# A change to a kernel

A Trainium2 kernel in raw Bass. Each change is traced through the code before it is run; then its result is given, and at the end why.

## The kernel

This version passes the check below. Parts that the changes do not touch are left out, as marked.

~~~python
from contextlib import ExitStack
import numpy as np
import concourse.bass as bass
from concourse import mybir
F32 = mybir.dt.float32
F32R = mybir.dt.float32r
I32 = mybir.dt.int32
U32 = mybir.dt.uint32
ALU = mybir.AluOpType
ACT = mybir.ActivationFunctionType
AX = mybir.AxisListType.X
P = 128
B, S, D = 16, 64, 512
NT = B * S // P
DC = D // P
N = B * S
HALF = N // 2
EPS = 1e-5
NEG = -1e9
H0, WIN = 8, 16
HD0 = S // H0
PADL = WIN // 2
KW = D + WIN - 1
# ... lines 24 to 29 left out
M3 = 4
INTER, BLK, RANK = 1792, 32, 16
# ... lines 32 to 52 left out
    at, cols = {}, 0
    for name, a in parts.items():
        at[name] = (cols, cols + a.shape[1])
# ... lines 56 to 63 left out
def lay_out(i):
# ... lines 65 to 71 left out
    def rows(v):
# ... lines 73 to 97 left out
    inter = f["L3_xattn_interference"].reshape(DC, 4, 1, M3, M3)
    inter = np.broadcast_to(inter, (DC, 4, P // 16, M3, M3)).reshape(DC, P, M3).transpose(1, 0, 2).reshape(P, -1)
    a["small3"] = np.concatenate([f[f"L3_xattn_b{n}"].reshape(DC, P).T for n in "qkv"]
                                 + [inter, rows(f["L3_xattn_amp"]), rows(f["L3_xattn_bo"])], 1)
# ... lines 102 to 109 left out
X, XT, CT, C, CONST = 0, 4096, 8192, 12288, 16384
CONST_AT = constants()[1]
NCONST = (max(b for _, b in CONST_AT.values()) + 7) // 8 * 8
SMALL = CONST + NCONST
R = (SMALL + 1024 + 7) // 8 * 8
WORDS = 53200
# ... lines 116 to 122 stand in the diff
        self.sem, self.base, self.total = sem, base, total
    def __call__(self, n):
        assert n > 0
        return self.sem, self.base + n
class Machine:
    def __init__(self, nc, ctx, dram, out):
        self.nc, self.ctx, self.dram, self.out = nc, ctx, dram, out
        self.at = (nc.sbuf_base + 31) // 32 * 32
        self.A = self.buf("arena", 0, R)
        self.plain, self.split, self.words = None, None, 0
        self.bank = ctx.enter_context(nc.psum_tensor("banks", [P, 8, 512], F32))
        self.spare, self.fresh = [], 156
        self.vector_self, self.vector_own = self.sem("vector_self"), 0
        self.half_set, self.var_done, self.rstd_done, self.xn_done = (
            self.sem(n) for n in ("half_set", "var_done", "rstd_done", "xn_done"))
        self.turned, self.xt_done = self.sem("turned"), self.sem("xt_done")
    def sem(self, name, total=None):
        if self.fresh:
            self.fresh -= 1
            s = Sem(self.ctx.enter_context(self.nc.semaphore(name)), 0, total)
        else:
            old = self.spare.pop(0)
            s = Sem(old.sem, old.base + old.total, total)
        if total:
            self.spare.append(s)
        return s
    def buf(self, name, at, words, dtype=F32):
        assert at + words <= WORDS and at % 8 == 0
        return self.nc.alloc_sbuf_tensor_at(name, [P, words], dtype, offset=self.at + 4 * at)
    def use(self, name, words, split=0):
# ... lines 153 to 155 left out
    def f(self, at, n, *shape):
        if at < R:
            t = self.A[:, at:at + n]
        elif at < R + self.words:
            t = self.plain[:, at - R:at - R + n]
        else:
            return self.r(at, n, *shape).bitcast(F32)
        return shaped(t, shape)
# ... lines 164 to 167 left out
    def const(self, name):
        lo, hi = CONST_AT[name]
        return self.A[:, CONST + lo:CONST + hi]
    def load(self, sp, to, src, sem, part=P):
        sp.dma_start(self.f(to, src.shape[-1])[0:part, :], src).then_inc(sem.sem, 16)
    def own(self, v, ins):
        ins.then_inc(self.vector_self.sem, 1)
        self.vector_own += 1
        v.wait_ge(*self.vector_self(self.vector_own))
    def moments(self, v, norm, t):
        f = self.f
        self.own(v, v.bn_stats(f(STAT + 6 * t, 6), f(X + t * D, D)))
        ins = v.bn_aggr(f(MEAN + 2 * t, 2), f(STAT + 6 * t, 6))
        if t % 4 == 3:
            self.own(v, ins)
            var = f(MEAN + 2 * (t - 3), 8, 4, 2)[:, :, 1]
            v.tensor_scalar(f(RSTD + t - 3, 4), var, EPS, None, ALU.add).then_inc(self.var_done.sem, 1)
# ... lines 185 to 189 left out
    def rsqrt_half(self, g, norm, h):
        f = self.f
        g.wait_ge(*self.var_done(2 * norm + h + 1))
        g.tensor_tensor(f(RSTD + 4 * h, 4), f(RSTD + 4 * h, 4), f(HALVES, 4), ALU.pow).then_inc(self.rstd_done.sem, 1)
    def scale(self, v, norm, xn):
        f = self.f
        for t in range(NT):
            if t % 4 == 0:
                v.wait_ge(*self.rstd_done(2 * norm + t // 4 + 1))
            v.tensor_scalar(f(xn + t * D, D), f(X + t * D, D), f(MEAN + 2 * t, 1), f(RSTD + t, 1), ALU.subtract,
                            ALU.mult).then_inc(self.xn_done.sem, 1)
def mm(pe, dst, lhsT, rhs, k=0, n=1):
    return pe.matmul(dst, lhsT=lhsT, rhs=rhs, start=(k == 0), stop=(k == n - 1))
def mm3(pe, dst, lhsT, rhs, k, n):
    for x, (i, j) in enumerate(((0, 0), (0, 1), (1, 0))):
        s = pe.matmul(dst, lhsT=lhsT[i], rhs=rhs[j], start=(k == 0 and x == 0), stop=(k == n - 1 and x == 2))
    return s
def stay_busy(m, pe, b, n):
    for _ in range(n):
        mm(pe, m.bank[:, b, 0:256], m.const("ident"), m.A[:, CONST:CONST + 256])
def turn4(m, pe, b, src):
    for c in range(DC):
        s = pe.transpose(m.bank[:, b, c * P:(c + 1) * P], src[:, c * P:(c + 1) * P], m.const("ident"))
    return s
def spread(t, count, step, n):
    return bass.AP(t.tensor, t.offset, [list(t.ap[0]), [step, count], [1, n]])
def attn0(m):
    f, A, bank, dram = m.f, m.A, m.bank, m.dram
    m.use("window", 2 * NT * KW + (1 + WIN) * D, 2 * WIN * D)
    K0, V0 = R, R + NT * KW
# ... lines 220 to 241 stand in the diff
    for what, t in todo:
        if what == "k" and t < 5:
            place[what, t] = t
        elif what == "q" and t in Q_BANK:
# ... lines 246 to 248 left out
    cuts = [slice(c * P, (c + 1) * P) for c in range(4)]
    scale0 = HD0 ** -0.5
    bias0 = f(W0 + 4 * P, 4)
    dots = f(DOTS, WIN * D, WIN, D)
    hi, lo = m.r(ATT, WIN * D, WIN, D), m.r(ATT + WIN * D, WIN * D, WIN, D)
    def over_w(at, cut):
        return f(at, D)[:, cut].unsqueeze(1).broadcast_to([P, WIN, P])
    def sync(sp):
        m.load(sp, W0, dram["w0"], w0_in)
# ... lines 258 to 262 left out
    def tensor(pe):
        pe.wait_ge(*w0_in(16))
        for n, (what, t) in enumerate(todo):
# ... lines 266 to 273 left out
            mm(pe, bank[:, b, :], f(W0 + "qkv".index(what) * P, P),
               f((XT if what == "q" else C) + t * D, D)).then_inc(proj_mm.sem, 1)
        pe.wait_ge(*const_in(16))
        pe.wait_ge(*proj_out(24))
        at = CONST + CONST_AT["selw"][0] + P - 16
        begun = set()
        for w in range(WIN):
            if w >= 3:
                pe.wait_ge(*max_done(w - 2))
            for t in TURN:
# ... lines 284 to 288 left out
                second = (w, t // 2) in begun
                begun.add((w, t // 2))
                pe.matmul(bank[t // 2 * 32:t // 2 * 32 + 32, 5 + w % 3, :], lhsT=sel, rhs=f(PROD + t * D, D),
                          start=not second, stop=second).then_inc(dots_mm.sem, 1)
# ... lines 293 to 320 stand in the diff
                to_out((n - 5) // 2)
        to_out(30)
        to_out(31)
    def vector(v):
        def scale(t):
            if t % 4 == 0:
                v.wait_ge(*m.rstd_done(t // 4 + 1))
            v.tensor_scalar(f(XT + t * D, D), f(X + t * D, D), f(MEAN + 2 * t, 1), f(RSTD + t, 1), ALU.subtract,
                            ALU.mult).then_inc(m.xn_done.sem, 1)
        def top(w):
# ... lines 331 to 335 left out
            v.tensor_tensor(f(TOP, D), bank[:, 5 + w % 3, :], f(TOP, D), ALU.max).then_inc(max_done.sem, 1)
        v.wait_ge(*x_in[0](16))
        for t in range(4):
            m.moments(v, 0, t)
# ... lines 340 to 343 left out
        for t in range(5, NT):
            m.moments(v, 0, t)
        for t in range(4, NT):
            scale(t)
        v.wait_ge(*pads_set(4))
        for w in range(WIN):
            for i, ts in enumerate(ON_V):
# ... lines 351 to 356 left out
                v.tensor_tensor(spread(f(PROD + t * D, D), n, step * D, D), bank[:, Q_BANK[t]:Q_BANK[t] + n, :],
                                spread(f(K0 + t * KW + w, D), n, step * KW, D), ALU.mult).then_inc(prod_v.sem, 1)
                if i == 1 and w:
                    top(w - 1)
        top(WIN - 1)
# ... lines 362 to 399 stand in the diff
        for at in (K0, V0):
            kv = f(at, NT * KW, NT, KW)
            g.memset(kv[:, :, 0:PADL], 0.0).then_inc(pads_set.sem, 1)
            g.memset(kv[:, :, PADL + D:KW], 0.0).then_inc(pads_set.sem, 1)
        g.memset(f(TOP, D), -3e38).then_inc(pads_set.sem, 1)
        m.rsqrt(g, 0)
        g.wait_ge(*pads_set(4))
        for w in range(WIN):
            for t in ON_G:
                if w == 0:
                    g.wait_ge(*proj_out(todo.index(("q", t)) + 1))
                else:
# ... lines 412 to 424 stand in the diff
            act.wait_ge(*proj_mm(n + 1))
            b = bank[:, place[what, t], :]
            if what == "q":
                to = b if t in Q_BANK else f(XT + t * D, D)
            else:
                to = f((K0 if what == "k" else V0) + t * KW + PADL, D)
            j = "qkv".index(what)
            act.activation(to, b, ACT.Identity, bias=bias0[:, j:j + 1]).then_inc(proj_out.sem, 1)
        for w in range(WIN):
            act.wait_ge(*dots_mm(NT * (w + 1)))
            act.activation(f(DOTS + w * D, D), bank[:, 5 + w % 3, :], ACT.Copy).then_inc(dots_out.sem, 1)
        act.activation(seltr[:, :], f(CONST + CONST_AT["selt"][0], NT * P), ACT.Copy).then_inc(selt_done.sem, 1)
        for c, cut in enumerate(cuts):
# ... lines 438 to 444 stand in the diff
def gate_rows(m, act, mm_sem, mm_at, out_sem, to):
    for h in range(2):
        act.wait_ge(*mm_sem(mm_at + h + 1))
        act.activation(m.f(to + h * HALF, HALF)[0:E0, :], m.bank[0:E0, 4 + h, :], ACT.Copy).then_inc(out_sem.sem, 1)
def gate_turn(m, pe, rows_done, turned, to):
    pe.wait_ge(*rows_done(2))
    for t in range(NT):
        s = pe.transpose(m.bank[:, 7, t * E0:(t + 1) * E0], m.f(to + t * P, P)[0:E0, :], m.const("ident")[0:E0, 0:E0])
    s.then_inc(turned.sem, 1)
def ffn0(m):
    f, r, A, bank, dram = m.f, m.r, m.A, m.bank, m.dram
    LOT = DC * D
    XN, WREP = R, R + 4096
    GATE = R + 4096 + 128
    LOG = GATE + 32
    TOP8, IDX, TMP = LOG + 64, LOG + 128, LOG + 192
    STAGED = R + 6144
    XTS = R + 12288
# ... lines 463 to 468 left out
    ghi, glo, gate_mm, rows_done, gate_turned = (
        m.sem(f"ffn0_{n}", k) for n, k in (("ghi", 1), ("glo", 1), ("gate_mm", 2), ("rows", 2), ("gturned", 1)))
# ... lines 471 to 487 left out
    def tensor(pe):
# ... lines 489 to 496 left out
        for h in range(2):
            for c in range(DC):
                gs = [r(GS + x * 32 + c * E0, E0) for x in (0, 1)]
                s = mm3(pe, bank[0:E0, 4 + h, :], gs, [x[:, c, h * HALF:(h + 1) * HALF] for x in xs], c, DC)
            s.then_inc(gate_mm.sem, 1)
        gate_turn(m, pe, rows_done, gate_turned, XN)
        for e in range(E0):
            pe.wait_ge(*elo(e + 1))
            for t in range(NT):
                if e:
                    pe.wait_ge(*x_done((e - 1) * NT + t + 1))
                elif t == 7:
                    pe.wait_ge(*wrep_done(1))
                for c in range(DC):
                    s = mm3(pe, bank[:, t, :], [x[:, c, t * P:(t + 1) * P] for x in xs], es(e, c), c, DC)
# ... lines 512 to 517 stand in the diff
            v.tensor_tensor(xs[1][:, :, t * P:(t + 1) * P], bank[:, t % 4, :].rearrange("p (c n) -> p c n", c=DC),
                            xs[0][:, :, t * P:(t + 1) * P].bitcast(F32), ALU.subtract).then_inc(xlo.sem, 1)
        v.wait_ge(*ghi(1))
        v.tensor_tensor(r(GS + 32, 32), f(GATE, 32), r(GS, 32).bitcast(F32), ALU.subtract).then_inc(glo.sem, 1)
        v.wait_ge(*gate_turned(1))
# ... lines 523 to 530 left out
        v.tensor_tensor(f(TMP, NT), top[:, :, 1], top[:, :, 0], ALU.subtract).then_inc(gap_done.sem, 1)
        v.wait_ge(*frac_done(1))
        m.own(v, v.tensor_scalar(f(TMP + 8, NT), f(TMP, NT), 1.0, None, ALU.add))
        m.own(v, v.reciprocal(f(TMP + 8, NT), f(TMP + 8, NT)))
# ... lines 535 to 542 left out
        v.tensor_tensor(f(WREP, 64, E0, NT), pick[0], pick[1], ALU.add).then_inc(wrep_done.sem, 1)
        v.wait_ge(*wrep_done(1))
        for e in range(E0):
            for t in range(NT):
                v.wait_ge(*expert_mm(e * NT + t + 1))
                x = f(X + t * D, D)
                v.scalar_tensor_tensor(x, bank[:, t, :], f(WREP + e * NT + t, 1), x, ALU.mult, ALU.add).then_inc(x_done.sem, 1)
# ... lines 550 to 573 left out
    def pool(g):
        g.wait_ge(*start)
        for e in range(E0):
            g.wait_ge(*ehi(e + 1))
            g.tensor_tensor(r(EXS + e % 2 * 2 * LOT + LOT, LOT), f(STAGED + e % 3 * LOT, LOT),
                            r(EXS + e % 2 * 2 * LOT, LOT).bitcast(F32), ALU.subtract).then_inc(elo.sem, 1)
# ... lines 580 to 587 left out
def attn1(m):
    f, A, bank, dram = m.f, m.A, m.bank, m.dram
    XN, KE, KV, KET = R, R + 4096, R + 8192, R + 24576
# ... lines 591 to 616 left out
    def tensor(pe):
# ... lines 618 to 642 left out
        def widen(t):
# ... lines 644 to 646 left out
            mm(pe, bank[:, t % 2, :], A[:, at:at + P], f(KE, D)).then_inc(wide_mm.sem, 1)
# ... lines 648 to 656 left out
        for t in range(NT):
# ... lines 658 to 662 left out
            mm(pe, bank[:, 6 + t % 2, :], f(KV + t * P, P), f(XN + t * D, D)).then_inc(o_mm.sem, 1)
            mix(t // NL, t % NL)
    def vector(v):
# ... lines 666 to 670 left out
        v.wait_ge(*m.rstd_done(2 * 2 + 2))
        m.own(v, v.tensor_tensor(f(NBIAS, NT), f(MEAN, 2 * NT, NT, 2)[:, :, 0], f(RSTD, NT), ALU.mult))
        v.tensor_scalar(f(NBIAS, NT), f(NBIAS, NT), -1.0, None, ALU.mult).then_inc(nbias_done.sem, 1)
        for t in range(NT):
            v.wait_ge(*kv_mm(t + 1))
            v.scalar_tensor_tensor(f(KV + t * P, P), bank[:, 2 + t % 2, 0:P], f(KSUM + t, 1), m.const("block8"),
                                   ALU.mult, ALU.mult).then_inc(kv_done.sem, 1)
        v.wait_ge(*sums_mm(1))
        v.reciprocal(f(KE, D), bank[:, 4, :]).then_inc(rsum_done.sem, 1)
# ... lines 680 to 692 left out
    def scalar(act):
# ... lines 694 to 706 left out
        for t in range(NT):
            act.activation(f(XN + t * D, D), f(X + t * D, D), ACT.Exp, scale=f(RSTD + t, 1),
                           bias=f(NBIAS + t, 1)).then_inc(xe_done.sem, 1)
# ... lines 710 to 712 left out
        for hi, at, done in ((ups[0], UP, up_hi), (downs[0], DOWN, down_hi)):
# ... lines 714 to 722 left out
    def pool(g):
        def low_of(pair, at, done, out, k):
            cut = slice(k * 1024, (k + 1) * 1024)
# ... lines 726 to 734 left out
        for c in range(DC):
            if c >= 2:
                m.rsqrt_half(g, 3, c - 2)
            cut = slice(c * D, (c + 1) * D)
# ... lines 739 to 743 left out
def ffn1(m):
    f, bank, dram = m.f, m.bank, m.dram
# ... lines 746 to 751 left out
    LOG, TOP, RW = LOG1, TOP1, RW1
# ... lines 753 to 824 left out
    def vector(v):
        v.wait_ge(*start)
        def scale(t):
# ... lines 828 to 926 left out
    def pool(g):
# ... lines 928 to 934 left out
        def rstd(t):
            g.wait_ge(*ln_var(2 * t + 2))
            g.tensor_tensor(f(RSTD + t, 1), f(RSTD + t, 1), f(HALVES, 1), ALU.pow).then_inc(ln_rstd.sem, 1)
# ... lines 938 to 973 left out
def attn2(m):
    f, r, bank, dram, nc = m.f, m.r, m.bank, m.dram, m.nc
    STG_Q, STG_O, STG_KV = R, R + 2048, R + 4096
    QT, SC = XT, C + 2048
# ... lines 978 to 985 left out
    LQ, LA = DC * QH2 * D2, QH2 * HALF
# ... lines 987 to 999 left out
    use_mm, score_mm, turn_mm = m.sem("attn2_use_mm"), m.sem("attn2_score_mm"), m.sem("attn2_turn_mm")
    bank_v, bank_a = m.sem("attn2_bank_v"), m.sem("attn2_bank_a")
    rot_copied, rot_sin, rot_add = m.sem("attn2_rot"), m.sem("attn2_sin"), m.sem("attn2_rot_add")
    score_read, sub_done, exp_done, sum_done, att_done, turn_out = (
# ... lines 1004 to 1038 left out
    def tensor(pe):
# ... lines 1040 to 1101 left out
        def apply(g, h):
            for k in range(2):
# ... lines 1104 to 1106 left out
                for bp in (2 * k, 2 * k + 1):
                    for b2, to in enumerate(pair):
                        rows = slice(b2 * 64, b2 * 64 + 64)
# ... lines 1110 to 1185 left out
    def vector(v):
# ... lines 1187 to 1228 left out
        def softmax_top(g, h):
# ... lines 1230 to 1232 left out
            rows, top = f(sc, 1024, 16, 64), f(SOFT + 32 * h, 16)
# ... lines 1234 to 1240 left out
        def softmax_sum(g, h):
            rows, tot = f(SC + h * 1024, 1024, 16, 64), f(SOFT + 32 * h + 16, 16)
# ... lines 1243 to 1245 left out
        def apply_low(g, h, pieces=range(4)):
            for j in pieces:
                u = ("a", g, h, j)
                k, b2 = j // 2, j % 2
                lo, hi = (x[:, :, 2 * k * P:(2 * k + 2) * P].rearrange("p h (b c q) -> p b h c q", b=2, c=2)[:, :, :, b2, :]
# ... lines 1251 to 1295 left out
    def scalar(act):
# ... lines 1297 to 1317 left out
        def exps(g, h):
            rows = f(SC + h * 1024, 1024)
# ... lines 1320 to 1329 left out
        def apply_high(g, h):
            for j in range(4):
                u = "a", g, h, j
                k, b2 = j // 2, j % 2
                hi = ats[0][:, :, 2 * k * P:(2 * k + 2) * P].rearrange("p h (b c q) -> p b h c q", b=2, c=2)[:, :, :, b2, :]
# ... lines 1335 to 1371 left out
    def pool(g_):
        def rotary(u):
# ... lines 1374 to 1376 left out
            g_.tensor_tensor(rot, rot, f(SIN + h * HALF, HALF), ALU.mult).then_inc(rot_sin.sem, 1)
        def divide(g, h):
            rows, tot = f(SC + h * 1024, 1024, 16, 64), f(SOFT + 32 * h + 16, 16)
            g_.wait_ge(*sum_done(2 * g + h + 1))
            g_.tensor_tensor(rows, rows, tot.unsqueeze(2).broadcast_to([P, 16, 64]), ALU.mult).then_inc(att_done.sem, 1)
# ... lines 1382 to 1384 left out
        for g in range(G2):
# ... lines 1386 to 1391 left out
            if nxt:
                g_.wait_ge(*wq_hi(g + 2))
                for lo in (0, LQ // 2):
                    cut = slice(lo, lo + LQ // 2)
                    g_.tensor_tensor(wqs[1][:, cut], f(STG_Q, LQ)[:, cut], wqs[0][:, cut].bitcast(F32),
                                     ALU.subtract).then_inc(wq_lo.sem, 1)
# ... lines 1398 to 1409 left out
def ffn2(m):
    f, bank, dram = m.f, m.bank, m.dram
    WT, CENT, XN = R + 12288, C + 2048, R + 19456
# ... lines 1413 to 1417 left out
    ahot_done, dots_mm, sub_done, exp_done = (
        m.sem(f"ffn2_{n}") for n in ("ahot", "dots_mm", "sub", "exp"))
# ... lines 1420 to 1432 left out
    def tensor(pe):
# ... lines 1434 to 1453 left out
        mm(pe, bank[:, 5, :], f(QSEL + 32, P)[0:NCL, :], f(AHOT, D)[0:NCL, :]).then_inc(rsel_mm.sem, 1)
# ... lines 1455 to 1460 left out
    def vector(v):
# ... lines 1462 to 1471 left out
        v.tensor_scalar(f(AHOT, D), f(ASG, D), m.const("posid")[:, 0:1], None, ALU.is_equal).then_inc(ahot_done.sem, 1)
        v.wait_ge(*m.sm3_in(16))
        m.own(v, v.tensor_scalar(f(SI, 16), f(SM3 + 12, 16), 0.1, f(SM3 + 28, 1), ALU.mult, ALU.mult))
        for T in range(DC):
# ... lines 1476 to 1479 left out
            v.tensor_tensor(mix, mix, m.const("ident"), ALU.add)
# ... lines 1481 to 1486 left out
        m.own(v, v.tensor_reduce(top8, b7, axis=AX, op=ALU.max))
        v.tensor_tensor(dt, b7, wide8, ALU.subtract).then_inc(sub_done.sem, 1)
        v.wait_ge(*exp_done(1))
        m.own(v, v.tensor_reduce(top8, dt, axis=AX, op=ALU.add))
# ... lines 1491 to 1494 left out
        m.own(v, v.tensor_reduce(top8, dt, axis=AX, op=ALU.max))
        v.wait_ge(*count_mm(1))
        m.own(v, v.tensor_scalar(f(QSEL + 16, 1)[0:NCL, :], bank[0:NCL, 6, 0:1], 0.0, None, ALU.is_gt))
        v.tensor_scalar(f(QSEL + 32, P)[0:NCL, :], f(ONES, P)[0:NCL, :], f(QSEL + 16, 1)[0:NCL, :], None,
                        ALU.mult).then_inc(csel_done.sem, 1)
        for t in range(NT):
            y, x = f(YS[t % 2], D), f(X + t * D, D)
            v.wait_ge(*dense_mm(t + 1))
            v.tensor_tensor(y, bank[:, t % 4, :], f(CENT + DC * NCL, D), ALU.add).then_inc(y_done.sem, 1)
            v.wait_ge(*sel_done(t + 1))
            v.scalar_tensor_tensor(x, y, f(QSEL + t, 1), x, ALU.mult, ALU.add).then_inc(x_done.sem, 1)
            v.wait_ge(*x_done(t + 1))
            m.moments(v, 6, t)
    def scalar(act):
# ... lines 1509 to 1513 left out
        act.wait_ge(*sub_done(1))
        act.activation(f(DT, 512), f(DT, 512), ACT.Exp, scale=10.0).then_inc(exp_done.sem, 1)
        act.wait_ge(*rsel_mm(1))
        act.activation(f(RSEL, D), bank[:, 5, :], ACT.Copy).then_inc(rsel_done.sem, 1)
    def pool(g):
        m.rsqrt(g, 5)
        g.wait_ge(*rsel_done(1))
        for t in range(NT):
            y = f(YS[t % 2], D)
            g.wait_ge(*y_done(t + 1))
            g.tensor_tensor(y, y, f(RSEL, D), ALU.mult).then_inc(sel_done.sem, 1)
            if t % 4 == 3:
                m.rsqrt_half(g, 6, t // 4)
    m.end, m.y_read = x_done(NT), y_done(NT)
    return tensor, vector, scalar, pool, sync
def attn3(m):
    f, A, bank, dram = m.f, m.A, m.bank, m.dram
    BQK, BKM, BVS = R + 8760, R + 8768, R + 6656
# ... lines 1532 to 1538 stand in the diff
    scale3 = 8 ** -0.5
    m.w1_in, m.w1_last, vd_in = m.sem("ffn3_w1_in"), m.sem("ffn3_w1_last"), m.sem("attn3_vd_in")
    fold_mm, fold_out, bias_mm, bias_out, mask_bias = (
        m.sem(f"attn3_{n}") for n in ("fold_mm", "fold_out", "bias_mm", "bias_out", "mask_bias"))
    vn_mm, vn_out, q_mm, q_out, k_mm, k_out, bo_done = (
        m.sem(f"attn3_{n}") for n in ("vn_mm", "vn_out", "q_mm", "q_out", "k_mm", "k_out", "bo"))
    zero_set, vx_done, score_mm, score_read, exp_done = (
# ... lines 1546 to 1552 stand in the diff
        return f(at, P).rearrange("p (h d m) -> p h m d", h=4, d=8)
    def sync(sp):
        m.load(sp, C1S, dram["c1"], m.c1_in)
        sp.wait_ge(*fold_mm(12))
        sp.wait_ge(*vn_out(NT))
        for T in range(DC):
            if T:
                sp.wait_ge(*vx_done(2 * T))
            for rep in range(2):
                for b2 in range(2):
                    dst = f(VD, 16 * P, NT, 2, P)[rep * S:(rep + 1) * S, :, b2, :]
                    src = A[b2 * S:(b2 + 1) * S, VN:VN + NT * D].rearrange("p (t f) -> p t f", t=NT)
# ... lines 1565 to 1569 left out
    def tensor(pe):
# ... lines 1571 to 1586 left out
        for T in range(DC):
# ... lines 1588 to 1597 left out
        def k_rows(T, h, b, chunks):
            for c in chunks:
                s = mm(pe, bank[:, b, :], f(FW["k"] + c * D + T * P, P), f(CT + c * N + h * HALF, HALF), c, DC)
            if chunks[-1] == DC - 1:
                s.then_inc(k_mm.sem, 1)
# ... lines 1603 to 1621 left out
        def score(j):
            T, u = j // UN, j % UN
            pe.wait_ge(*k_out(2 * T + u // 2 + 1))
# ... lines 1625 to 1627 left out
            else:
                pe.wait_ge(*k_out(2))
            for p in range(2):
                for b2 in range(2):
                    b = 4 * u + 2 * p + b2
                    for h in range(4):
                        rows = slice(32 * h, 32 * h + 32)
                        s = mm(pe, bank[b2 * S:(b2 + 1) * S, h, p * 256:(p + 1) * 256], f(QT + T * N + b * S, S)[rows, :],
                               f(KX + b * 256, 256)[rows, :])
            s.then_inc(score_mm.sem, 1)
        def turn(j, h):
            pe.wait_ge(*exp_done(j + 1))
# ... lines 1640 to 1678 left out
        for j in range(NU):
# ... lines 1680 to 1685 left out
                turn(j, h)
            n = (j + 5) // 2
            if n < 2 * DC:
                if j == 0:
# ... lines 1690 to 1696 stand in the diff
            times_v(j)
    def vector(v):
        v.wait_ge(*start)
        m.scale(v, 6, XN)
        v.wait_ge(*bias_out(2))
        v.tensor_tensor(f(BKM, 16, DC, M3), f(BQK + 4, DC).unsqueeze(2).broadcast_to([P, DC, M3]),
                        m.const("is_m").unsqueeze(1).broadcast_to([P, DC, M3]), ALU.mult).then_inc(mask_bias.sem, 1)
        for t in range(NT):
            v.wait_ge(*vn_mm(t + 1))
            v.tensor_tensor(f(VN + t * D, D), bank[:, t, :], f(BVS, D), ALU.add).then_inc(vn_out.sem, 1)
        def top(j):
            scores = bank[:, 0:4, :].rearrange("p h (g k) -> p (h g) k", k=S)
            pr, top = f(PR[j], 2048, 32, S), f(SOFT, 32)
            v.wait_ge(*score_mm(j + 1))
# ... lines 1711 to 1715 left out
            v.tensor_tensor(pr, scores, top.unsqueeze(2).broadcast_to([P, 32, S]), ALU.subtract).then_inc(score_read.sem, 1)
        def divide(j):
            T, u = j // UN, j % UN
            v.wait_ge(*o_mm(j + 1))
            v.reciprocal(f(INV, 256), bank[:, 6, 256:512]).then_inc(inv_done.sem, 1)
            v.wait_ge(*inv_done(j + 1))
            v.tensor_tensor(f(OT + T * N + u * 256, 256), bank[:, 6, 0:256], f(INV, 256), ALU.mult).then_inc(ot_done.sem, 1)
        top(0)
        top(1)
        for j in range(NU):
            if j:
                divide(j - 1)
            if j + 2 < NU:
                top(j + 2)
        divide(NU - 1)
    def scalar(act):
# ... lines 1732 to 1736 left out
        act.activation(f(BQK, 8), bank[:, 6, 0:8], ACT.Copy).then_inc(bias_out.sem, 1)
        act.activation(f(BVS, D), bank[:, 7, :], ACT.Copy).then_inc(bias_out.sem, 1)
        def queries(i):
            T, h = i // 2, i % 2
# ... lines 1741 to 1757 stand in the diff
            act.activation(pr, pr, ACT.Exp, scale=scale3).then_inc(exp_done.sem, 1)
        def turned(j):
            for h in range(4):
                act.wait_ge(*turn_mm(4 * j + h + 1))
                if j:
# ... lines 1763 to 1770 stand in the diff
                "p (c n) -> p c n", c=DC), ACT.Copy).then_inc(m.xt_done.sem, 1)
        for i in range(6):
            queries(i)
        exps(0)
        act.wait_ge(*zero_set(1))
        for k in range(M3):
            s = act.activation(f(ONE + k // 2 * 32 + k * 8, 8), m.const("m_half")[:, 2 * (k % 2):2 * (k % 2) + 1].broadcast_to(
                [P, 8]), ACT.Copy)
        s.then_inc(one_set.sem, 1)
        for j in range(NU):
            if j == 0:
                queries(6)
                queries(7)
            if j + 1 < NU:
# ... lines 1785 to 1791 stand in the diff
            x = f(X + t * D, D)
            g.wait_ge(*m.xn_done(40 + t + 1))
            g.tensor_tensor(x, x, f(SM3 + 29, D), ALU.add).then_inc(bo_done.sem, 1)
        g.wait_ge(*q_mm(8))
        for a in range(2):
            g.memset(vx[:, :, a, :, 2 - 2 * a:4 - 2 * a, :].rearrange("p b h m d -> p b h (m d)"), 0.0).then_inc(zero_set.sem, 1)
        def values(T, h):
            g.wait_ge(*vd_in(64 * (T + 1)))
            if T:
                g.wait_ge(*o_mm(UN * (T - 1) + 2 * h + 2))
            for k in range(M3):
                s = g.tensor_scalar(vx[:, 8 * h:8 * h + 8, k // 2, :, k, :].rearrange("p b h d -> p b h d"),
# ... lines 1804 to 1819 stand in the diff
def ffn3(m):
    f, bank, dram = m.f, m.bank, m.dram
    OT, W1, W2 = R + 20480, R, R + 24576
    XN, C2, HS, EQ = C, C + 2048, R + 21504, R + 31744
    K1, K2 = DC * INTER, NI * D
    xs = [shaped(m.buf(f"x3_{n}", at, DC * N, F32R)[:, :], (DC, N)) for n, at in (("hi", XT), ("lo", CT))]
    w1s = [m.buf(f"w1_{n}", at, K1, F32R) for n, at in (("hi", R + 7168), ("lo", W1))]
    w2s = [m.buf(f"w2_{n}", at, K2, F32R) for n, at in (("hi", R + 14336), ("lo", W2))]
    c1s = [m.buf(f"c1_{n}", at, DC * 96, F32R) for n, at in (("hi", C1H), ("lo", C1S))]
    c2s, c2h = m.buf("c2_stacked", C2, INTER, F32R), m.buf("c2_high", XN, INTER, F32R)
    low, lowh = m.buf("low_stacked", XN, N, F32R), m.buf("low_high", XN + 1024, N, F32R)
    hts = [m.buf(f"ht_{n}", at, 2 * D, F32R) for n, at in (("hi", HS + 1024), ("lo", HS + 2048))]
# ... lines 1832 to 1838 left out
    hturned, ht_hi, ht_lo, out_mm, x_done = (m.sem(f"ffn3_{n}") for n in ("hturned", "ht_hi", "ht_lo", "out_mm", "x"))
    units = [(t, j, min(D, INTER - j * D)) for t in range(NT) for j in range(4)]
    NU = len(units)
    def sync(sp):
# ... lines 1843 to 1845 left out
        for t in range(NT):
            sp.wait_ge(*x_done(t + 1))
            sp.dma_start(m.out[t * P:(t + 1) * P, :], f(X + t * D, D)).then_inc(stored.sem, 16)
        sp.wait_ge(*stored(16 * NT))
    def tensor(pe):
# ... lines 1851 to 1871 left out
        def inter(u):
# ... lines 1873 to 1875 left out
            mm(pe, bank[:, u % 2, 0:wd], low[0:96, t * P:(t + 1) * P], c2s[0:96, j * D:j * D + wd]).then_inc(inter_mm.sem, 1)
# ... lines 1877 to 1884 left out
        def out(w):
# ... lines 1886 to 1894 left out
            s.then_inc(out_mm.sem, 1)
# ... lines 1896 to 1927 left out
    def vector(v):
        v.wait_ge(*c1_hi(1))
        v.tensor_tensor(c1s[1][:, :], f(C1S, DC * 96), c1s[0][:, :].bitcast(F32), ALU.subtract).then_inc(c1_lo.sem, 1)
        def add_wo(t):
# ... lines 1932 to 1934 left out
            v.tensor_tensor(x, bank[:, t % 4, :], x, ALU.add).then_inc(wo_add.sem, 1)
            v.wait_ge(*wo_add(t + 1))
            m.moments(v, 7, t)
        def scale(t):
            if t % 4 == 0:
                v.wait_ge(*m.rstd_done(2 * 7 + t // 4 + 1))
            if t >= 4:
                v.wait_ge(*m.turned(40 + t - 3))
            v.tensor_scalar(f(XN + t % 4 * D, D), f(X + t * D, D), f(MEAN + 2 * t, 1), f(RSTD + t, 1), ALU.subtract,
                            ALU.mult).then_inc(m.xn_done.sem, 1)
        def x_low(t):
            v.wait_ge(*m.xt_done(40 + t + 1))
            v.tensor_tensor(xs[1][:, :, t * P:(t + 1) * P], bank[:, 4 + t % 4, :].rearrange("p (c n) -> p c n", c=DC),
                            xs[0][:, :, t * P:(t + 1) * P].bitcast(F32), ALU.subtract).then_inc(xlo.sem, 1)
# ... lines 1949 to 1963 left out
        v.tensor_tensor(c2s[32:64, :], f(C2, INTER)[32:64, :], c2h[32:64, :].bitcast(F32),
                        ALU.subtract).then_inc(c2_lo.sem, 1)
        for h in range(2):
# ... lines 1967 to 1969 left out
            v.tensor_tensor(low[64:96, h * HALF:(h + 1) * HALF], bank[64:96, h, :],
                            lowh[64:96, h * HALF:(h + 1) * HALF].bitcast(F32), ALU.subtract).then_inc(low_lo.sem, 1)
        def pick(u):
# ... lines 1973 to 1976 left out
            rows = bank[:, u % 2, 0:wd].rearrange("p (n k) -> p n k", k=BLK)
            v.wait_ge(*inter_mm(u + 1))
            m.own(v, v.tensor_reduce(tops, rows, axis=AX, op=ALU.max))
            v.tensor_tensor(blocks, rows, tops.unsqueeze(2).broadcast_to([P, nb, BLK]), ALU.is_equal).then_inc(inter_read.sem, 1)
# ... lines 1981 to 1994 left out
        def h_low(w):
            wd = units[w][2]
            cut = slice(w % 2 * D, w % 2 * D + wd)
# ... lines 1998 to 2016 left out
    def scalar(act):
# ... lines 2018 to 2028 left out
        def w2_high(j):
            lo, hi = j * 4 * D, min(K2, (j + 1) * 4 * D)
# ... lines 2031 to 2045 left out
        for rows in (slice(0, 32), slice(64, 96)):
            act.activation(c2s[rows, :], f(C2, INTER)[rows, :], ACT.Copy)
        act.wait_ge(*c2_lo(1))
        for h in range(2):
            act.wait_ge(*low_mm(h + 1))
            cut = slice(h * HALF, (h + 1) * HALF)
            act.activation(low[0:64, cut], bank[0:64, h, :], ACT.Copy)
            act.activation(lowh[64:96, cut], bank[64:96, h, :], ACT.Copy).then_inc(low_hi.sem, 1)
        for w in range(NU):
            wd = units[w][2]
            cut = slice(w % 2 * D, w % 2 * D + wd)
# ... lines 2057 to 2060 left out
    def pool(g):
# ... lines 2062 to 2065 left out
        def w2_low(k):
            lo, hi = k * D, (k + 1) * D
# ... lines 2068 to 2111 left out
~~~

## The check

Each version is built for the chip and then run in the instruction-level simulator with its race detector on. The run must end, and the outputs must be finite and agree with the reference within bounds. A version can fail by a data race, a semaphore race, a deadlock, NaN or inf, wrong values, a read of memory that it has not written, or a refusal by the build. The simulator fills memory that was never written with NaN and refuses most reads of bytes that still belong to an earlier tile.

## Change 1, to the kernel above

~~~diff
--- before.py
+++ after.py
@@ -116,7 +116,7 @@
 STAT, MEAN, RSTD, HALVES, NBIAS, W0 = SMALL, SMALL + 48, SMALL + 64, SMALL + 72, SMALL + 80, SMALL + 96
 SOFT = SMALL + 960
 def shaped(t, shape):
-    names = "abc"[:len(shape)]
+    names = "abcd"[:len(shape)]
     return t.rearrange(f"p ({' '.join(names)}) -> p {' '.join(names)}", **dict(zip(names, shape))) if shape else t
 class Sem:
     def __init__(self, sem, base=0, total=None):
@@ -220,22 +220,26 @@
     TOP, PROD = V0 + NT * KW, CT
     DOTS = TOP + D
     ATT = DOTS + WIN * D
-    AV, SLOTS, SUM = DOTS, 8, PROD + 2048
+    SUM, MOM = PROD + 2048, TOP
+    SLOTS = [K0 + 1024 * i for i in range(4)] + [XT + 1024 * i for i in range(4)]
+    CUT = D // 2
     seltr = m.buf("selt_split", CT, NT * P, F32R)
     w0_in, const_in = m.sem("w0_in", 16), m.sem("const_in", 16)
     x_in, c_in = [m.sem(f"x_in{h}", 16) for h in range(2)], [m.sem(f"c_in{h}", 16) for h in range(2)]
     pads_set, proj_mm, proj_out = (m.sem(n, k) for n, k in (("pads_set", 5), ("proj_mm", 24), ("proj_out", 24)))
     prod_v, prod_g, dots_mm, dots_out, max_done = (
         m.sem(n, k) for n, k in (("prod_v", 48), ("prod_g", 48), ("dots_mm", 128), ("dots_out", 16), ("max", 16)))
-    sub_done, exp_done, sum_mm, sum_done, att_done, hi_done, low_done = (
-        m.sem(n, 4) for n in ("sub", "exp0", "sum_mm", "sum_done", "att", "att_hi", "att_low"))
+    sub_done, exp_done, sum_mm, sum_done, hi_done = (
+        m.sem(n, 4) for n in ("sub", "exp0", "sum_mm", "sum_done", "att_hi"))
+    att_v, att_g, low_v, low_g = (m.sem(n, 2) for n in ("att_v", "att_g", "att_low_v", "att_low_g"))
     selt_done, wide_mm, av_done, pair_done, out_mm = (
         m.sem(n, k) for n, k in (("selt_done", 1), ("wide_mm", 64), ("av_done", 64), ("pair_done", 32), ("out0_mm", 32)))
     add_done = m.sem("add0_done", NT)
     ON_V, ON_G = ((0, 2), (4, 6), (7,)), (1, 3, 5)
     Q_BANK = {0: 0, 2: 1, 4: 2, 6: 3, 7: 4}
     TURN = (0, 2, 1, 4, 6, 3, 7, 5)
-    PAIRS = ((0, 2), (1, 3), (4, 6), (5, 7))
+    QUADS = ((0, 2, 4, 6), (1, 3, 5, 7))
+    SUM_BANK = (0, 1, 6, 7)
     todo = ([("k", t) for t in range(NT)] + [("v", t) for t in range(4)] + [("q", t) for t in range(NT)]
             + [("v", t) for t in range(4, NT)])
     place, ring = {}, 0
@@ -293,28 +297,34 @@
         for c, cut in enumerate(cuts):
             pe.wait_ge(*exp_done(c + 1))
             for w in range(WIN):
-                s = mm(pe, bank[:, c, 0:P], m.const("ident"), dots[:, w, cut], w, WIN)
+                s = mm(pe, bank[:, SUM_BANK[c], 0:P], m.const("ident"), dots[:, w, cut], w, WIN)
             s.then_inc(sum_mm.sem, 1)
-        stay_busy(m, pe, 7, 22)
+        stay_busy(m, pe, 4, 10)
         pe.wait_ge(*selt_done(1))
-        pe.wait_ge(*low_done(4))
+        pe.wait_ge(*sum_done(2))
+        pe.wait_ge(*low_v(2))
         def to_out(k):
             p = k // 8
             pe.wait_ge(*pair_done(k + 1))
+            if k == 8:
+                pe.wait_ge(*sum_done(4))
             if k % 8 == 0 and p >= 2:
                 pe.wait_ge(*add_done(2 * (p - 1)))
             for i in range(2):
-                s = mm(pe, bank[:, 4 + p % 2 * 2 + i, :], f(W0 + 3 * P, P), f(AV + (2 * k % SLOTS * 2 + i) * D, D),
-                       k % 8, 8)
+                s = mm(pe, bank[:, 4 + p % 2 * 2 + i, :], f(W0 + 3 * P, P), f(SLOTS[2 * k % 8] + i * D, D), k % 8, 8)
             s.then_inc(out_mm.sem, 1)
         for n in range(4 * WIN):
-            p, w = n // WIN, n % WIN
+            half, q, w = n // (2 * WIN), n // WIN % 2, n % WIN
             if n >= 2:
                 pe.wait_ge(*av_done(n - 1))
+            if n == 2 * WIN:
+                pe.wait_ge(*low_g(2))
             for x, part in enumerate((hi, lo)):
-                for i, t in enumerate(PAIRS[p]):
+                for i in (0, 2, 1, 3):
+                    t = QUADS[q][i]
                     rows = slice(t // 2 * 32, t // 2 * 32 + 32)
-                    s = pe.matmul(bank[:, n % 2 * 2 + i, :], lhsT=seltr[rows, t * P:(t + 1) * P], rhs=part[rows, w, :],
+                    s = pe.matmul(bank[:, n % 2 * 2 + i // 2, i % 2 * CUT:(i % 2 + 1) * CUT],
+                                  lhsT=seltr[rows, t * P:(t + 1) * P], rhs=part[rows, w, half * CUT:(half + 1) * CUT],
                                   start=x == 0, stop=x == 1)
             s.then_inc(wide_mm.sem, 1)
             if n % 2 and n >= 5:
@@ -362,38 +372,46 @@
         v.wait_ge(*max_done(WIN))
         for cut in cuts:
             v.tensor_tensor(dots[:, :, cut], dots[:, :, cut], over_w(TOP, cut), ALU.subtract).then_inc(sub_done.sem, 1)
-        def divide(c):
+        def inverse(c):
             v.wait_ge(*sum_mm(c + 1))
-            v.reciprocal(f(SUM, D)[:, cuts[c]], bank[:, c, 0:P]).then_inc(sum_done.sem, 1)
+            v.reciprocal(f(SUM, D)[:, cuts[c]], bank[:, SUM_BANK[c], 0:P]).then_inc(sum_done.sem, 1)
+        for c in range(2):
+            inverse(c)
             v.wait_ge(*sum_done(c + 1))
-            v.tensor_tensor(dots[:, :, cuts[c]], dots[:, :, cuts[c]], over_w(SUM, cuts[c]), ALU.mult).then_inc(att_done.sem, 1)
-        def low(c):
+            v.tensor_tensor(dots[:, :, cuts[c]], dots[:, :, cuts[c]], over_w(SUM, cuts[c]), ALU.mult).then_inc(att_v.sem, 1)
+        for c in range(2):
             v.wait_ge(*hi_done(c + 1))
             v.tensor_tensor(lo[:, :, cuts[c]], dots[:, :, cuts[c]], hi[:, :, cuts[c]].bitcast(F32),
-                            ALU.subtract).then_inc(low_done.sem, 1)
-        divide(0)
-        for c in range(1, 4):
-            divide(c)
-            low(c - 1)
-        low(3)
+                            ALU.subtract).then_inc(low_v.sem, 1)
+        inverse(2)
+        inverse(3)
         def add(p):
+            half, q = p // 2, p % 2
             v.wait_ge(*out_mm(8 * (p + 1)))
-            for i, t in enumerate(PAIRS[p]):
-                x = f(X + t * D, D)
-                v.scalar_tensor_tensor(x, bank[:, 4 + p % 2 * 2 + i, :], bias0[:, 3:4], x, ALU.add,
-                                       ALU.add).then_inc(add_done.sem, 1)
-            for i, t in enumerate(PAIRS[p]):
-                v.wait_ge(*add_done(2 * p + i + 1))
-                m.moments(v, 1, t)
+            for i in range(2):
+                x = spread(f(X + QUADS[q][2 * i] * D + half * CUT, CUT), 2, 2 * D, CUT)
+                v.scalar_tensor_tensor(x, bank[:, 4 + p % 2 * 2 + i, :].rearrange("p (t n) -> p t n", t=2),
+                                       bias0[:, 3:4], x, ALU.add, ALU.add).then_inc(add_done.sem, 1)
+            for i, t in enumerate(QUADS[q]):
+                v.wait_ge(*add_done(2 * p + i // 2 + 1))
+                ins = v.bn_stats(f(MOM + 12 * t + 6 * half, 6), f(X + t * D + half * CUT, CUT))
+                if half:
+                    m.own(v, ins)
+                    ins = v.bn_aggr(f(MEAN + 2 * t, 2), f(MOM + 12 * t, 12))
+            if half:
+                m.own(v, ins)
+                v.tensor_scalar(f(RSTD, NT, 4, 2)[:, :, q], f(MEAN, 2 * NT, 4, 2, 2)[:, :, q, 1], EPS, None,
+                                ALU.add).then_inc(m.var_done.sem, 1)
         for n in range(4 * WIN):
-            p, w = n // WIN, n % WIN
+            half, q, w = n // (2 * WIN), n // WIN % 2, n % WIN
             v.wait_ge(*wide_mm(n + 1))
-            if n >= SLOTS:
-                v.wait_ge(*out_mm((n - SLOTS) // 2 + 1))
-            v.tensor_tensor(f(AV + n % SLOTS * 2 * D, 2 * D, 2, D), bank[:, n % 2 * 2:n % 2 * 2 + 2, :],
-                            spread(f(V0 + PAIRS[p][0] * KW + w, D), 2, 2 * KW, D), ALU.mult).then_inc(av_done.sem, 1)
-            if w == 7 and p:
-                add(p - 1)
+            if n >= 8:
+                v.wait_ge(*out_mm((n - 8) // 2 + 1))
+            v.tensor_tensor(f(SLOTS[n % 8], 1024, 4, CUT), bank[:, n % 2 * 2:n % 2 * 2 + 2, :].rearrange(
+                "p b (t n) -> p (b t) n", t=2), spread(f(V0 + q * KW + half * CUT + w, CUT), 4, 2 * KW, CUT),
+                ALU.mult).then_inc(av_done.sem, 1)
+            if w == 7 and n >= WIN:
+                add(n // WIN - 1)
         add(3)
     def pool(g):
         g.memset(f(HALVES, NT), -0.5).then_inc(m.half_set.sem, 1)
@@ -412,13 +430,31 @@
                     g.wait_ge(*dots_mm(NT * (w - 1) + TURN.index(t) + 1))
                 g.tensor_tensor(f(PROD + t * D, D), f(XT + t * D, D), f(K0 + t * KW + w, D),
                                 ALU.mult).then_inc(prod_g.sem, 1)
+        def divide(c):
+            g.wait_ge(*sum_done(c + 1))
+            g.tensor_tensor(dots[:, :, cuts[c]], dots[:, :, cuts[c]], over_w(SUM, cuts[c]), ALU.mult).then_inc(att_g.sem, 1)
+        def low(c):
+            g.wait_ge(*hi_done(c + 1))
+            g.tensor_tensor(lo[:, :, cuts[c]], dots[:, :, cuts[c]], hi[:, :, cuts[c]].bitcast(F32),
+                            ALU.subtract).then_inc(low_g.sem, 1)
+        def rstd(q):
+            g.wait_ge(*m.var_done(2 + q + 1))
+            at = f(RSTD, NT, 4, 2)[:, :, q]
+            return g.tensor_tensor(at, at, f(HALVES, 4), ALU.pow)
+        divide(2)
         for k in range(2 * WIN):
-            at = AV + 2 * k % SLOTS * 2 * D
+            a, b = f(SLOTS[2 * k % 8], 1024), f(SLOTS[2 * k % 8 + 1], 1024)
             g.wait_ge(*av_done(2 * k + 2))
-            g.tensor_tensor(f(at, 2 * D), f(at, 2 * D), f(at + 2 * D, 2 * D), ALU.add).then_inc(pair_done.sem, 1)
-            if k == 27:
-                m.rsqrt_half(g, 1, 0)
-        m.rsqrt_half(g, 1, 1)
+            g.tensor_tensor(a, a, b, ALU.add).then_inc(pair_done.sem, 1)
+            if k == 2:
+                divide(3)
+            if k == 5:
+                low(2)
+            if k == 8:
+                low(3)
+            if k == 28:
+                rstd(0).then_inc(m.rstd_done.sem, 1)
+        rstd(1).then_inc(m.rstd_done.sem, 1)
     def scalar(act):
         act.wait_ge(*w0_in(16))
         for n, (what, t) in enumerate(todo):
@@ -438,7 +474,7 @@
             act.wait_ge(*sub_done(c + 1))
             act.activation(dots[:, :, cut], dots[:, :, cut], ACT.Exp, scale=scale0).then_inc(exp_done.sem, 1)
         for c, cut in enumerate(cuts):
-            act.wait_ge(*att_done(c + 1))
+            act.wait_ge(*(att_v(c + 1) if c < 2 else att_g(c - 1)))
             act.activation(hi[:, :, cut], dots[:, :, cut], ACT.Copy).then_inc(hi_done.sem, 1)
     m.end = add_done(NT)
     return tensor, vector, scalar, pool, sync
@@ -512,6 +548,7 @@
                 s.then_inc(expert_mm.sem, 1)
     def vector(v):
         v.wait_ge(*start)
+        v.wait_ge(*m.rstd_done(4))
         m.scale(v, 1, XN)
         for t in range(NT):
             v.wait_ge(*m.xt_done(t + 1))
@@ -1532,7 +1569,7 @@
     FW = {"k": R + 24576, "q": R + 26624, "v": R + 28672}
     KX, QT, VN, OT, XN = R + 12288, R + 16384, C, R + 20480, R + 20480
     VX, PT, VD, W1 = R + 26624, R + 8832, R, R
-    ONE, INV, KRAW = W0 + 768, R + 10880, R + 11296
+    ONE, INV = W0 + 768, R + 10880
     UN = 4
     NU = DC * UN
     PR = [R + 2048, R + 6144, R + 4096] + [(XT, R + 6144, XT + 2048)[j % 3] for j in range(3, NU)]
@@ -1546,7 +1583,7 @@
         m.sem(f"attn3_{n}") for n in ("zero", "vx", "score_mm", "score_read", "exp"))
     one_set, inv_done, turn_mm, turn_out, o_mm, ot_done = (
         m.sem(f"attn3_{n}") for n in ("one", "inv", "turn_mm", "turn_out", "o_mm", "ot"))
-    m.c1_in, k_raw = m.sem("ffn3_c1_in"), m.sem("attn3_k_raw")
+    m.c1_in = m.sem("ffn3_c1_in")
     start = m.end
     vx = f(VX, 16 * 2 * P).rearrange("p (b a h m d) -> p b a h m d", b=16, a=2, h=4, m=M3)
     def by_state(at):
@@ -1690,7 +1727,7 @@
                     pe.wait_ge(*q_out(8))
                     k_rows(1, 0, 7, range(DC))
                 elif j % 2:
-                    pe.wait_ge(*k_raw(n - 2))
+                    pe.wait_ge(*k_out(n))
                     k_rows(n // 2, n % 2, 7, range(2))
                 else:
                     k_rows(n // 2, n % 2, 7, range(2, DC))
@@ -1741,17 +1778,14 @@
             act.wait_ge(*q_mm(i + 1))
             act.activation(f(QT + T * N + h * HALF, HALF), bank[:, 4 + i % 4, :], ACT.Identity,
                            bias=f(BQK + T, 1)).then_inc(q_out.sem, 1)
-        def first_keys(h):
-            act.wait_ge(*k_mm(h + 1))
+        def keys(T, h, b=7):
+            act.wait_ge(*k_mm(2 * T + h + 1))
+            if T:
+                act.wait_ge(*score_mm(UN * (T - 1) + 2 * h + 2))
             for k in range(M3):
-                s = act.activation(f(KX + h * 2048, 2048, 8, M3, S)[:, :, k, :], bank[:, h, :].rearrange(
-                    "p (b s) -> p b s", s=S), ACT.Identity, scale=m.const("is_m")[:, k:k + 1], bias=f(BKM + k, 1))
+                s = act.activation(f(KX + h * 2048, 2048, 8, M3, S)[:, :, k, :], bank[:, b, :].rearrange(
+                    "p (b s) -> p b s", s=S), ACT.Identity, scale=m.const("is_m")[:, k:k + 1], bias=f(BKM + T * M3 + k, 1))
             s.then_inc(k_out.sem, 1)
-        def raw_keys(n):
-            act.wait_ge(*k_mm(n + 1))
-            if n > 2:
-                act.wait_ge(*k_out(n))
-            act.activation(f(KRAW, HALF), bank[:, 7, :], ACT.Copy).then_inc(k_raw.sem, 1)
         def exps(j):
             pr = f(PR[j], 2048)
             act.wait_ge(*score_read(j + 1))
@@ -1763,8 +1797,8 @@
                     act.wait_ge(*o_mm(j))
                 act.activation(f(PT + h * 512, 512), bank[:, 4 + h % 2, :], ACT.Copy).then_inc(turn_out.sem, 1)
         act.wait_ge(*mask_bias(1))
-        first_keys(0)
-        first_keys(1)
+        keys(0, 0, 0)
+        keys(0, 1, 1)
         for t in range(NT):
             act.wait_ge(*m.turned(32 + t + 1))
             act.activation(f(XT, DC * N, DC, N)[:, :, t * P:(t + 1) * P], bank[:, 2 + t % 6, :].rearrange(
@@ -1785,7 +1819,7 @@
                 exps(j + 1)
             turned(j)
             if j % 2 == 0 and j // 2 + 2 < 2 * DC:
-                raw_keys(j // 2 + 2)
+                keys((j // 2 + 2) // 2, j // 2 % 2)
     def pool(g):
         g.memset(f(ONE, 64), 0.0).then_inc(zero_set.sem, 1)
         for t in range(NT):
@@ -1804,16 +1838,7 @@
                                     f(VD + h * 1024, 1024).rearrange("p (b h m d) -> p b h m d", b=8, h=4, m=M3)[:, :, :, k, :],
                                     m.const("m_half")[:, 2 * (k % 2):2 * (k % 2) + 1], None, ALU.mult)
             s.then_inc(vx_done.sem, 1)
-        def keys(T, h):
-            g.wait_ge(*k_raw(2 * T + h - 1))
-            g.wait_ge(*score_mm(UN * (T - 1) + 2 * h + 2))
-            for k in range(M3):
-                s = g.tensor_scalar(f(KX + h * 2048, 2048, 8, M3, S)[:, :, k, :], f(KRAW, HALF, 8, S),
-                                    m.const("is_m")[:, k:k + 1], f(BKM + T * M3 + k, 1), ALU.mult, ALU.add)
-            s.then_inc(k_out.sem, 1)
         for n in range(2 * DC):
-            if n > 1:
-                keys(n // 2, n % 2)
             values(n // 2, n % 2)
     m.ot_done, m.o_mm, m.bo_done = ot_done, o_mm, bo_done
     return tensor, vector, scalar, pool, sync
~~~

### Trace

1. Hunks in order.
- `shaped`: a fourth dimension letter.
- attn0 setup: `SLOTS` (4 in K0, 4 in XT), `MOM = TOP`, `CUT = 256`, `QUADS`, `SUM_BANK`, and new semaphores att_v/att_g/low_v/low_g.
- attn0 tensor: sum banks 0,1,6,7; `stay_busy` on bank 4; new waits; the wide matmul writes four half-bank pieces per n.
- attn0 vector: divide and low only for c = 0,1; new `add`; the AV multiply has shape [4,256].
- attn0 pool: divide/low for c = 2,3, and `rstd(q)`.
- attn0 scalar: the wait is chosen by c.
- ffn0 vector: extra `rstd_done(4)`.
- attn3: KRAW and k_raw removed; key expansion moves from pool to ACT.

2. Addresses. KW = 527, so V0 = R+4216, TOP = R+8432, DOTS = R+8944. The K0 slots span R..R+4096, below V0. The XT slots span 4096..8192, ending at CT. Each holds 4*256 = 1024 words. Do old readers of K or of scaled XT remain? The last K products feed dots_mm(128), then dots_out, sub, exp and sum_mm. PE waits `sum_done(2)` and `low_v(2)` before the first wide matmul, and the first slot write waits `wide_mm(1)`. Every old reader is behind that chain.

3. PSUM use outside the wide loop. Sums land in 0,1,6,7. The dots used 5..7, drained by ACT and `top` before the exponentials. n=0 writes banks 0,1 after `sum_done(2)`. n=1 writes banks 2,3, whose Q rows were last read in the products. `to_out` for p=1 writes 6,7 from k=8, after `sum_done(4)`. p=0 writes 4,5; `stay_busy` ran in 4 on the same engine. Clean between engines.

4. Slot ring. n=8 waits out_mm(1), and n=10 waits out_mm(2). Pair k=0 used slots 0,1, and its output matmul follows pair_done(1). For n=63 the wait is out_mm(28): slot 7 was last in pair 27. Correct.

5. Layout of AV. The wide piece i goes to bank n%2*2+i//2, half i%2. `"p b (t n) -> p (b t) n"` gives pieces 0..3 in order. The V operand starts at V0+q*KW+half*256+w with step 2*KW, tiles q, q+2, q+4, q+6, equal to QUADS[q]. Output bank i then holds pieces 2i and 2i+1, and `add` writes X tiles QUADS[q][2i] and the one 2*D on. These agree.

6. Wide accumulation. Can two groups share a bank while open? Take n=0, q=0. The loops are `for x, part in enumerate((hi, lo))`, then `for i in (0, 2, 1, 3)`, with `start=x == 0, stop=x == 1`. The issued order is:
- hi, i=0: bank 0 cols 0..255, start.
- hi, i=2: bank 1 cols 0..255, start.
- hi, i=1: bank 0 cols 256..511, start.
- hi, i=3: bank 1 cols 256..511, start.
- lo, i=0: bank 0 cols 0..255, no start; then the other three.

All outputs cover 128 partitions, so every quadrant. The Trainium skill, on the PSUM page, states that a first_mm matmul clears the written bits of the whole 2 KiB bank in the quadrants it writes, whichever columns it names, and that a later matmul without it overwrites where the bit is clear. So hi i=1 clears the bits that hi i=0 set in columns 0..255.

7. Consequence. lo i=0 finds clear bits and overwrites: bank 0 columns 0..255 hold only selt times lo. lo i=1 finds its bits set and adds correctly. Likewise i=2 is spoiled in bank 1 and i=3 is right. Pieces 0 and 2 (tiles 0,4 for q=0 and 1,5 for q=1) therefore carry attention weights equal to the rounding remainder, near zero. This repeats for all 64 n. Before the change each i had its own bank, so the two open groups did not meet. No later line rewrites these columns before the AV multiply.

8. Could a different row tile rescue this? `rows` sets only the contraction rows; the output quadrants are all four in every case. The earlier dots code relies on different output quadrants instead, with start once per quadrant (`begun`), which is a different situation. There is a second hazard: hi i=0 uses rows 0..31 and hi i=1 uses rows 32..63 into the same bank with one matmul between them. The PSUM page says writes from different row tiles into one bank can collide; whether the race check sees same-engine overlap is unknown.

9. Pool/ACT chain. Vector inverse(2) and inverse(3) come after low_v(2), which needs hi_done(2) from att_v. Pool divide(2) gives att_g(1), ACT gives hi_done(3); divide(3) at k=2, low(2) at k=5, low(3) at k=8. PE needs `low_g(2)` at n=32, while pair k=8 needs av_done(18). No cycle. SUM and dots reads on pool follow sum_done(3), which implies exp_done(3).

10. Moments. `add(2)` and `add(3)` aggregate two 6-word stats per tile from MOM+12t, 96 words inside TOP's 512. `[:, :, q, 1]` of (4,2,2) picks variances of tiles q+2a, matching RSTD (4,2). var_done reaches 3 and 4, awaited as `2 + q + 1`. add(2) is at n=55 and rstd(0) at k=28. `m.end` at 8 equals 4 adds of 2. ffn0 waits 4 before using interleaved RSTD.

11. attn3. ACT computes is_m*x + bias straight from PSUM, the same formula as pool's. PE at j=1 waits k_out(3), given by keys(1,0) after ACT's j=0; that needs score_mm(2). At j=3 it waits k_out(4), from keys(1,1), needing score_mm(4). Bank 7 is refilled only after it is read. The exact lookahead of `score` is in left-out lines; nothing printed shows a cycle. ACT may read PSUM.

12. Weighing. The ordering, slots and counts close. By the page, the interleaved start flags in one bank lose the hi part for half of the tiles on every schedule: half the tiles receive nearly no attention output in layer 0. The remaining doubt is whether clearing is modelled per bank, and whether same-engine row-tile writes are reported. The forecast is finite wrong values.

Verdict before the run: it gives wrong values (chance of passing: 14 in 100).

### Result

The version failed with a data race.

~~~text
PsumBankConflict: PSUM bank conflict (core 0): PE WRITE(banks) and the earlier PE WRITE(banks) both use PSUM bank 0, partitions 0-31, and nothing orders them: the earlier instruction is PE instruction #227 and engine PE is only synchronized with PE instructions through #184. PSUM collision: two Tensor Engine matmuls from different row tiles (stationary operands at SBUF partitions 0 and 32, tiling mode 32x128) write the same PSUM bank quadrant (partitions 0-127 and 0-127) without ordering. The PE array runs different row tiles of one tiling mode concurrently; on trn2 this is NRT error 1004 (PSUM_COLLISION) at 4 or more fp32 columns per matmul and silently wrong sums at 1-2 columns.
Prior Instruction I-470 :  PE Matmult wait:S[att_low_v]>=2 out=[dt.float32@banks_set:[[4096, 128], [1, 256]]] in=[dt.float32r@window_split_51_set:[[16384, 32], [1, 256]], dt.float32r@selt_split_52_set:[[1024, 32], [1, 128]]] start_tensor_calc=True stop_tensor_calc=False tile_size=(32, 128) tile_position=(0, 0) 
Current Instruction I-472 :  PE Matmult out=[dt.float32@banks_set+256:[[4096, 128], [1, 256]]] in=[dt.float32r@window_split_51_set+524288:[[16384, 32], [1, 256]], dt.float32r@selt_split_52_set+33024:[[1024, 32], [1, 128]]] start_tensor_calc=True stop_tensor_calc=False tile_size=(32, 128) tile_position=(32, 0) 
~~~

## Trying a fix

Step 8 found it: I-470 and I-472 are hi i=0 and i=1, row tiles 0 and 32, both in bank 0. Pairing `QUADS` tiles by `t // 2` gives each bank one row tile. Steps 6 and 7 hold too: both parts of a piece must finish before its neighbour starts.

~~~diff
--- before.py
+++ after.py
@@ -239,5 +239,5 @@
     Q_BANK = {0: 0, 2: 1, 4: 2, 6: 3, 7: 4}
     TURN = (0, 2, 1, 4, 6, 3, 7, 5)
-    QUADS = ((0, 2, 4, 6), (1, 3, 5, 7))
+    QUADS = ((0, 1, 2, 3), (4, 5, 6, 7))
     SUM_BANK = (0, 1, 6, 7)
     todo = ([("k", t) for t in range(NT)] + [("v", t) for t in range(4)] + [("q", t) for t in range(NT)]
@@ -320,11 +320,12 @@
             if n == 2 * WIN:
                 pe.wait_ge(*low_g(2))
-            for x, part in enumerate((hi, lo)):
-                for i in (0, 2, 1, 3):
-                    t = QUADS[q][i]
-                    rows = slice(t // 2 * 32, t // 2 * 32 + 32)
-                    s = pe.matmul(bank[:, n % 2 * 2 + i // 2, i % 2 * CUT:(i % 2 + 1) * CUT],
-                                  lhsT=seltr[rows, t * P:(t + 1) * P], rhs=part[rows, w, half * CUT:(half + 1) * CUT],
-                                  start=x == 0, stop=x == 1)
+            for side in range(2):
+                for x, part in enumerate((hi, lo)):
+                    for i in (side, side + 2):
+                        t = QUADS[q][i]
+                        rows = slice(t // 2 * 32, t // 2 * 32 + 32)
+                        s = pe.matmul(bank[:, n % 2 * 2 + i // 2, i % 2 * CUT:(i % 2 + 1) * CUT],
+                                      lhsT=seltr[rows, t * P:(t + 1) * P], rhs=part[rows, w, half * CUT:(half + 1) * CUT],
+                                      start=x == 0, stop=x == 1)
             s.then_inc(wide_mm.sem, 1)
             if n % 2 and n >= 5:
@@ -390,5 +391,5 @@
             v.wait_ge(*out_mm(8 * (p + 1)))
             for i in range(2):
-                x = spread(f(X + QUADS[q][2 * i] * D + half * CUT, CUT), 2, 2 * D, CUT)
+                x = spread(f(X + QUADS[q][2 * i] * D + half * CUT, CUT), 2, D, CUT)
                 v.scalar_tensor_tensor(x, bank[:, 4 + p % 2 * 2 + i, :].rearrange("p (t n) -> p t n", t=2),
                                        bias0[:, 3:4], x, ALU.add, ALU.add).then_inc(add_done.sem, 1)
@@ -401,5 +402,5 @@
             if half:
                 m.own(v, ins)
-                v.tensor_scalar(f(RSTD, NT, 4, 2)[:, :, q], f(MEAN, 2 * NT, 4, 2, 2)[:, :, q, 1], EPS, None,
+                v.tensor_scalar(f(RSTD + 4 * q, 4), f(MEAN + 8 * q, 8, 4, 2)[:, :, 1], EPS, None,
                                 ALU.add).then_inc(m.var_done.sem, 1)
         for n in range(4 * WIN):
@@ -409,5 +410,5 @@
                 v.wait_ge(*out_mm((n - 8) // 2 + 1))
             v.tensor_tensor(f(SLOTS[n % 8], 1024, 4, CUT), bank[:, n % 2 * 2:n % 2 * 2 + 2, :].rearrange(
-                "p b (t n) -> p (b t) n", t=2), spread(f(V0 + q * KW + half * CUT + w, CUT), 4, 2 * KW, CUT),
+                "p b (t n) -> p (b t) n", t=2), spread(f(V0 + 4 * q * KW + half * CUT + w, CUT), 4, KW, CUT),
                 ALU.mult).then_inc(av_done.sem, 1)
             if w == 7 and n >= WIN:
@@ -440,5 +441,5 @@
         def rstd(q):
             g.wait_ge(*m.var_done(2 + q + 1))
-            at = f(RSTD, NT, 4, 2)[:, :, q]
+            at = f(RSTD + 4 * q, 4)
             return g.tensor_tensor(at, at, f(HALVES, 4), ALU.pow)
         divide(2)
~~~

Each bank now holds tiles of one row group, and `av_done(n - 1)` orders its reuse at n by another. Each piece finishes both parts before the next start clears its bits. V, X, MEAN and RSTD addresses follow the consecutive quads, and every count is unchanged. The risk is a second fault behind the first, in the later pool handoffs or in the left-out order of attn3. Passing is the likelier outcome. Chance of passing: 80 in 100.

The patched version failed with a data race.

~~~text
RaceCondition: Single-core race (core 0)
WRITE(experts_1886) without proper synchronization with prior op READ(window_50) which is DVE instruction #193, but this WRITE is only synchronized with DVE instructions through #191. The current op is SDMA packets on HWDGE queue of SP (qSPDynamicHW) engines 0,1,2,3,4,5,6,7,8,9,10,11,12,13,14,15 (#8 on engine 0).
Prior Instruction I-1583 : DVE BNStatsAggregate wait:S[vector_self]>=16 out=[dt.float32@arena_49_set+18152:[[19120, 128], [1, 2]]] in=[dt.float32@window_50_set+8480:[[17136, 128], [1, 12]]] 
Current Instruction I-3108 :  SP DMACopy out=[dt.float32@experts_1886_set+8192:[[12288, 128], [1, 2048]]] in=[dt.float32@in_expert0_set+2048:[[16384, 128], [1, 2048]]] queue=qSPDynamicHW mode=Copy oob_is_err=True cce_op=AluOpType.bypass single_packet=False ant_dge_precooked=True  update:S[expert_in1]+=16
~~~

### A second try, on top of the first

The bank conflict is gone; a fault it hid shows. The write I-3108 to `experts` fills words 8192 to 10239 of the region at R, the second expert lot. The read I-1583 takes 12 words at 8480, which is TOP's 8432 plus 48: `MOM` of tile 4. Its `vector_self` count 16 fits: 10 in norm 0, 5 in `add(2)`, then tile 4's second `bn_stats`. In `add(3)` DVE #191 is the second addition, #192 that `bn_stats` and #193 this `bn_aggr`. So the load is ordered only behind `m.end = add_done(NT)`, likely through a left-out wait on `start`. The change put `MOM` in the window, while the old `STAT` lay in the arena. A repair must hold ffn0 until the aggregates finish. `var_done(4)` does; moving `MOM` would rest on left-out buffer addresses.

~~~diff
--- before.py
+++ after.py
@@ -478,5 +478,5 @@
             act.wait_ge(*(att_v(c + 1) if c < 2 else att_g(c - 1)))
             act.activation(hi[:, :, cut], dots[:, :, cut], ACT.Copy).then_inc(hi_done.sem, 1)
-    m.end = add_done(NT)
+    m.end = m.var_done(4)
     return tensor, vector, scalar, pool, sync
 def gate_rows(m, act, mm_sem, mm_at, out_sem, to):
~~~

Norm 0 raises `var_done` to 2, and `add(2)` and `add(3)` raise it to 4. The last increment follows `m.own` on the final `bn_aggr`, so it covers every `MOM` read and all eight additions. It depends on nothing in ffn0, so no cycle arises. Risks are a left-out load that does not wait on `m.end`, and a further fault in attn3, where ACT took over the keys. Passing stays likelier than not. Chance of passing: 80 in 100.

The patched version passed the check.

The run confirms that both reported conflicts are gone; no chip run was made. The patches cure them. The last try differs from the one before it in `m.end` alone, so that run tests this line by itself; the tile grouping and the order of the hi and lo matmuls were changed together and were not tested apart. It gives up two of the four row tiles per n, and `m.end` now holds every part of the next stage that waits on it until the variances of both quads are ready, not only the load that met `MOM`. "A repair must hold ffn0" is too strong: placing `MOM` outside the loaded words would also serve. That the load waits on `start` rested on left-out lines.

## Why change 1 failed

By the Trainium skill's PSUM page, two TensorE writes from different row tiles of one tiling mode into one bank and quadrant collide unless something orders them, and disjoint columns do not help. Before the change each i had its own bank.

The second fault has its own rule: a DMA may overwrite bytes that another engine reads only after a wait that covers their last reader. `add_done(NT)` counts the additions, and the last statistics follow them. Before the change `m.moments` kept its partial statistics in `STAT`, in the arena, where this load did not reach them.

The collision is real on the chip too: the same page reports error 1004 at four or more fp32 columns, and here there are 256.

The trace in hindsight. Step 8 named the pair but left it "unknown" whether the race check sees it, and hedged that such writes "can collide". The PSUM page had settled that they do. Step 12 then ranked wrong values first, although the pair is complete at the third wide matmul, before any lo matmul, and it said that the ordering closes, which was false for that pair.

Step 10 placed `MOM` inside TOP's words and counted `m.end` at 8, but did not ask what ffn0 may load there once that count is reached. `add(3)` still aggregates after its additions.

The bit-clearing fault of steps 6 and 7 is real by the page. Its numeric effect was not run. The patched version lacks it: `for side in range(2)` encloses the hi/lo loop, so each piece is complete before its neighbour starts, and a start clears bits, not data.

Among the counts, out_mm(28) at n=63 and `add(2)` at n=55 hold.

To carry over. When matmuls whose contraction takes only some of the 128 rows are packed into one PSUM bank, tabulate row tile against bank and quadrant for each pair with no wait between, since disjoint columns do not separate row tiles. Also check that no start falls in a bank quadrant whose earlier group is still open. When scratch moves into memory that the next stage loads, check that the wait in front of that load covers the last read of that scratch.
